# A change to a kernel

A Trainium2 kernel in raw Bass. Each change is traced through the code before it is run; then its result is given, and at the end why.

## The inputs

From the reference program:

~~~python
kernel_name = 'mk_conv_seq_d2_conv_nchw512_r2_0c22c0'
~~~

The reference program's inputs, by name, type and shape:

~~~text
x: float32 [4, 256, 32, 32]
L0_conv_Wb: float32 [256, 256]
L0_conv_Wc: float32 [256, 256]
L0_conv_Wd: float32 [256, 256]
L0_conv_gamma: float32 [1]
L1_conv_gamma: float32 [256]
L1_conv_beta: float32 [256]
L1_conv_wq: float32 [256, 256]
L1_conv_bq: float32 [256]
L1_conv_wk: float32 [256, 256]
L1_conv_bk: float32 [256]
L1_conv_wv: float32 [256, 256]
L1_conv_bv: float32 [256]
L1_conv_wp: float32 [256, 256]
L1_conv_bp: float32 [256]
~~~

## The kernel

This version passes the check below. Parts that the changes do not touch are left out, as marked.

~~~python
from contextlib import ExitStack
import concourse.bass as bass
from concourse import mybir
F32 = mybir.dt.float32
F32R = mybir.dt.float32r
ALU = mybir.AluOpType
ACT = mybir.ActivationFunctionType
AX_X = mybir.AxisListType.X
P = 128
IMAGES = 4
C = 256
KT = C // P
N = 1024
H = 512
NT = N // P
HEADS = 4
HD = C // HEADS
# ... lines 18 to 20 left out
QSCALE = HD ** -0.5
T0_IMAGE = NT
# ... lines 23 to 34 stand in the diff
    2: ["v0", "v1"], 3: ["v2", "v3"], 4: ["prev_out2"], 5: ["prev_out3"],
    6: [("av0", 0, 2)], 7: [("av0", 1, 2)],
# ... lines 37 to 40 left out
    24: [("av5", 0, 2)], 25: [("av5", 1, 2)], 26: ["next_qk2"], 27: ["next_qk3"],
    28: [("av6", 0, 2)], 29: [("av6", 1, 2)], 30: ["next_qk4", "next_qk5"],
# ... lines 43 to 49 stand in the diff
        self.names = [n for n in names if not (first and n.startswith("prev_"))
                      and not (last and n.startswith("next_"))]
        self.base, self.parity, self.first, self.last = base, parity, first, last
    def has(self, name):
        return name in self.names
    def number(self, name):
        return self.base + self.names.index(name)
    def bank(self, name):
        return (self.parity + self.names.index(name)) % 2
# ... lines 59 to 65 stand in the diff
BASE1_LAST = BASE1_MID + (IMAGES - 2) * len(LAYER1)
BASE_EPILOGUE = BASE1_LAST + len(LAYER1) - 8
def plan0(i, last=False):
    return Plan(LAYER0_LAST if last else LAYER0, BASE0 + len(LAYER0) * i, BASE0)
def plan1(i):
    if isinstance(i, int) and i == 0:
        return Plan(LAYER1, BASE1, BASE1, first=True)
# ... lines 73 to 78 stand in the diff
TRANS_CREDIT = 4
SPLIT_CREDIT = 2
GROUP_CREDIT = 6
EVAC_CREDIT = 2
FREE_CREDIT = 1
BQ, BK, BV, BP, GNW, GNB, GAMMA = 0, 2, 4, 6, 8, 10, 12
# ... lines 85 to 90 stand in the diff
def build(nc, x, xT, weights, vecs, out):
    y_dram = nc.dram_tensor("y_scratch", (IMAGES, KT, P, N), F32, kind="Internal").ap()
    ctx = ExitStack()
    with ctx:
        def sb(name, shape, dt=F32, scope=ctx):
            return scope.enter_context(nc.sbuf_tensor(name, shape, dt))
        def sem(name):
            return ctx.enter_context(nc.semaphore(name))
        vec = sb("vec", [P, NVEC])
        bq8 = sb("bq8", [P, 2])
        ident = sb("ident", [P, P])
        gavg = sb("gavg", [P, P])
        gn_mv = sb("gn_mv", [P, IMAGES, KT, 2])
# ... lines 104 to 113 left out
        rowsum = sb("rowsum", [P, 2])
        rsum = sb("rsum", [P, 2])
# ... lines 116 to 122 stand in the diff
        w_hi.update(bc_hi)
        w_lo.update(bc_lo)
        pt_hi = sb("pt_hi", [P, 2, NT, H], F32R)
        pt_lo = sb("pt_lo", [P, 2, NT, H], F32R)
        prob = sb("prob", [P, 2, N])
        h_hi = sb("h_hi", [P, KT, N], F32R)
# ... lines 129 to 152 stand in the diff
        y_res = sb("y_res", [P, 2, H])
        scores = ctx.enter_context(nc.psum_tensor("scores", [P, 2, N], F32))
        trans = ctx.enter_context(nc.psum_tensor("trans", [P, 2, H], F32))
        acc = ctx.enter_context(nc.psum_tensor("acc", [P, 2, H], F32))
        consts_ready = sem("consts_ready")
        vec_loaded = sem("vec_loaded")
        w_loaded = sem("w_loaded")
        w_high = sem("w_high")
        w_split = sem("w_split")
        x_loaded = sem("x_loaded")
        x_high = sem("x_high")
        x_split = sem("x_split")
        xT_loaded = sem("xT_loaded")
        xT_high = sem("xT_high")
        xT_split = sem("xT_split")
        res_loaded = sem("res_loaded")
        y_summed = sem("y_summed")
        y_ready = sem("y_ready")
        y_stored = sem("y_stored")
# ... lines 172 to 180 left out
        acc_high = sem("acc_high")
        acc_evac = sem("acc_evac")
# ... lines 183 to 185 left out
        gn_stats = sem("gn_stats")
        gn_dev_ready = sem("gn_dev_ready")
        gn_affine = sem("gn_affine")
        y_loaded = sem("y_loaded")
        h_full = sem("h_full")
        h_high = sem("h_high")
        h_split = sem("h_split")
        qk_stacked = [sem("qk_stacked0"), sem("qk_stacked1")]
# ... lines 194 to 199 left out
        CHUNK_DMA = 4 * 16
        QK_IMAGE = 4 * CHUNK_DMA
        def image_groups(step):
            return [g if isinstance(g, str) else g[0] for g in step
                    if isinstance(g, str) or g[1] == g[2] - 1]
        def flat(ap):
# ... lines 206 to 211 stand in the diff
        @block.sync
# ... lines 213 to 245 stand in the diff
                r = int(name[-1])
                pair, is_k, half, slot = r // 4, r % 4 >= 2, r % 2, r % 2
                cols = slice(half * H, (half + 1) * H)
                evacuated(plan, name)
                for n in range(2):
                    head, rows = 2 * pair + n, slice(n * HD, (n + 1) * HD)
                    for u in range(2):
                        if is_k:
                            dst, src = k_st[u * HD:(u + 1) * HD, :, head, cols], qk[rows, slot, :, :]
# ... lines 255 to 260 stand in the diff
                    sp.dma_start(y_res[:, o, :], y_dram[i, o, :, half * H:(half + 1) * H]).then_inc(yres_loaded, 16)
            def store(plan, name, i):
# ... lines 263 to 271 stand in the diff
                    sp.wait_ge(h_split, 4 * i + 4)
                    load_y(i + 1)
# ... lines 274 to 291 left out
        def _(pool):
# ... lines 293 to 313 left out
            def norm_chunk(n, c):
                k, half = c // 2, c % 2
                if c == 0:
                    wait_scalar(y_loaded, 16 * n + 16)
                    wait_scalar(gn_affine, n + 1)
                y = y_in[:, k, half, :]
                nc.gpsimd.tensor_scalar(y, y, gn_now[:, k:k + 1], gn_now[:, KT + k:KT + k + 1],
                                        ALU.mult, ALU.add).then_inc(h_full, 1)
            def norm_chunk_low(n, c):
                k, half = c // 2, c % 2
                pool.wait_ge(h_high, 4 * n + c + 1)
                dst = slice(half * H, (half + 1) * H)
                nc.gpsimd.tensor_tensor(h_lo[:, k, dst], y_in[:, k, half, :], h_hi[:, k, dst].bitcast(F32),
                                        ALU.subtract).then_inc(h_split, 1)
            def norm_root(n):
                images = slice(*GN_SETS[n])
                pool.wait_ge(gn_var_ready, n + 1)
                nc.gpsimd.tensor_tensor(gn_root[:, images, :], gn_var[:, images, :], minus_half[:, images, :],
                                        ALU.pow).then_inc(gn_root_ready, 1)
            def norm_step(n, steps, s):
                if s - 1 in steps:
                    norm_chunk_low(n, steps.index(s - 1))
                if s in steps:
                    norm_chunk(n, steps.index(s))
            with pool.Fori(0, IMAGES - 1) as i:
# ... lines 339 to 349 stand in the diff
                pair = (j // 2) % 2
                nc.gpsimd.tensor_tensor(o_lo[:, pair, :], o_sum[:, pair, :],
                                        o_hi[:, pair, :].bitcast(F32), ALU.subtract).then_inc(o_split, 1)
# ... lines 353 to 358 left out
            def image1(i):
                plan = plan1(i)
# ... lines 361 to 366 stand in the diff
            image1(0)
            with pool.Fori(1, IMAGES - 1) as i:
# ... lines 369 to 372 left out
        def _(act):
            act.sem_inc(exp_ready, EXP_CREDIT)
            def wait_acc(number):
                act.wait_ge(acc_done, GROUP_CREDIT + number + 1)
            def exp(t0, t):
                act.wait_ge(max_ready, t0 + t + 1)
                act.wait_ge(transposed, TRANS_CREDIT + 2 * (t0 + t) - 2)
                nc.scalar.activation(prob[:, t % 2, :], scores[:, t % 2, :], ACT.Exp,
                                     bias=negmax[:, t % 2:t % 2 + 1], scale=1.0,
                                     accum_out=rowsum[:, t % 2:t % 2 + 1]).then_inc(exp_ready, 1)
            def trans_high(t0, t, av_before):
                if t % 4 == 0 and av_before is not None:
                    wait_acc(av_before)
                for h in range(2):
                    act.wait_ge(transposed, TRANS_CREDIT + 2 * (t0 + t) + h + 1)
# ... lines 388 to 404 stand in the diff
                nc.scalar.activation(h_hi[:, k, half * H:(half + 1) * H], y_in[:, k, half, :], ACT.Copy)\
# ... lines 406 to 445 stand in the diff
                for j in range(2):
                    ins = nc.scalar.activation(
                        v_st[:, 2 * v + j, :, 0, :],
                        acc[:, plan.bank(name), j * C:(j + 1) * C].rearrange("p (h d) -> p h d", d=HD), ACT.Copy)
                ins.then_inc(acc_high, 1)
            def output_rows(plan, name, i):
# ... lines 452 to 454 left out
                wait_acc(plan.number(name))
                if j % 2 == 0:
                    act.wait_ge(o_split, FREE_CREDIT + 4 * i + max(j // 2 - 1, 0))
                nc.scalar.activation(o_sum[rows, pair, :], acc[HD:2 * HD, plan.bank(name), :], ACT.Identity,
                                     bias=vec[rows, BV + pair:BV + pair + 1], scale=1.0).then_inc(o_part, 1)
                if j % 2:
                    act.wait_ge(acc_evac, EVAC_CREDIT + plan.number(name) + 1)
                    nc.scalar.activation(o_hi[:, pair, :], o_sum[:, pair, :], ACT.Copy).then_inc(o_high, 1)
            def evacuate(plan, step, i):
                for name in image_groups(step):
# ... lines 465 to 469 left out
                        values_high(plan, name)
                    elif name == "prev_av7":
# ... lines 472 to 478 stand in the diff
            def image1(i):
                plan, t1 = plan1(i), T1_BASE + T1_IMAGE * i
# ... lines 481 to 500 left out
        def _(dve):
# ... lines 502 to 519 left out
            def wait_acc(number):
                dve.wait_ge(acc_done, GROUP_CREDIT + number + 1)
# ... lines 522 to 544 left out
            def norm_variance(n, plan):
# ... lines 546 to 548 left out
                wait_acc(plan.number("gn1"))
                dve.wait_ge(acc_evac, EVAC_CREDIT + plan.number("gn0") + 1)
                nc.vector.scalar_tensor_tensor(gn_var[:, images, :], dev, EPS, gn_var[:, images, :],
                                               ALU.add, ALU.add).then_inc(acc_evac, 1)
                dve.wait_ge(acc_evac, EVAC_CREDIT + plan.number("gn1") + 1)
                dve.sem_inc(gn_var_ready, 1)
            def norm_affine(n):
                first, end = GN_SETS[n]
                dve.wait_ge(gn_root_ready, n + 1)
                for m in range(first, end):
                    link(nc.vector.tensor_tensor(gn_scale[:, m, 0:KT], gn_root[:, m, :], vec[:, GNW:GNW + KT],
                                                 ALU.mult))
                    link(nc.vector.tensor_tensor(gn_scale[:, m, KT:2 * KT], gn_mean[:, m, :],
                                                 gn_scale[:, m, 0:KT], ALU.mult))
                    link(nc.vector.tensor_tensor(gn_scale[:, m, KT:2 * KT], vec[:, GNB:GNB + KT],
# ... lines 564 to 589 stand in the diff
                    wait_acc(plan.number(f"y{a}"))
                    nc.vector.scalar_tensor_tensor(y_out[:, a, :], acc[:, plan.bank(f"y{a}"), :],
                                                   vec[:, GAMMA:GAMMA + 1], y_out[:, a, :],
                                                   ALU.mult, ALU.add).then_inc(acc_evac, 1)
                    dve.wait_ge(acc_evac, EVAC_CREDIT + plan.number(f"y{a}") + 1)
                    col = ((i * KT + a % 2) * 2 + a // 2) * 6
                    nc.vector.bn_stats(y_stats[:, bass.ds(col, 6)], y_out[:, a, :]).then_inc(y_ready, 1)
# ... lines 597 to 649 stand in the diff
                for j in range(2):
                    ins = nc.vector.tensor_tensor(
# ... lines 652 to 654 left out
                ins.then_inc(acc_evac, 1)
            def output_add(plan, name, i):
# ... lines 657 to 660 left out
                nc.vector.tensor_tensor(o_sum[rows, pair, :], acc[0:HD, plan.bank(name), :],
                                        o_sum[rows, pair, :], ALU.add).then_inc(acc_evac, 1)
            def result(plan, name, i):
                n = int(name[-1])
                o = n % 2
                wait_acc(plan.number(name))
                dve.wait_ge(yres_loaded, 64 * i + 32 * (n // 2) + 32)
                nc.vector.scalar_tensor_tensor(y_res[:, o, :], acc[:, plan.bank(name), :],
                                               vec[:, BP + o:BP + o + 1], y_res[:, o, :],
                                               ALU.add, ALU.add).then_inc(acc_evac, 1)
# ... lines 671 to 687 left out
            for name in PROLOGUE:
                if name == "gn0":
                    norm_deviations(1, PLAN_PROLOGUE)
                elif name == "gn1":
# ... lines 692 to 698 stand in the diff
            def image1(i):
                plan, t1 = plan1(i), T1_BASE + T1_IMAGE * i
                for s in range(T1_IMAGE):
# ... lines 702 to 704 left out
                        row_max(t1, s + LAG)
                    trans_low(t1, s)
# ... lines 707 to 713 stand in the diff
            image1(IMAGES - 1)
            evacuate(PLAN_EPILOGUE, STEPS_EPILOGUE[0], IMAGES, 0)
        @block.tensor
        def _(pe):
# ... lines 718 to 724 left out
            def bank_free(number):
                pe.wait_ge(acc_evac, number + 1)
            def group(plan, name, pairs, cols=slice(0, H)):
                bank_free(plan.number(name))
                run(acc[:, plan.bank(name), cols], pairs).then_inc(acc_done, 1)
            def evacuated(number):
                pe.wait_ge(acc_evac, EVAC_CREDIT + number + 1)
            def over_k(w, m):
                return [pair for k in range(KT)
                        for pair in products((w(0, k), m(0, k)), (w(1, k), m(1, k)))]
# ... lines 735 to 744 left out
            wb, wc, wd, wq, wk, wv, wp = (w(n) for n in "bcdqkvp")
            abc = lambda part, k, cols: (wk_hi, wk_lo)[part][:, k, cols]
            col = lambda n, size: slice(n * size, (n + 1) * size)
            pe.wait_ge(w_split, 2)
            for ct in range(KT):
                bank_free(ct)
# ... lines 751 to 758 stand in the diff
                group(plan, name, [(gavg[:, :], rhs)], slice(0, (end - first) * KT * width))
            def image0(i, last):
# ... lines 761 to 768 left out
                def values(n):
                    half, ct = n // 2, n % 2
                    if ct == 0:
                        pe.wait_ge(pt_split, SPLIT_CREDIT + 2 * t0 + 8 * (half + 1))
                    group(plan, f"av{n}", [
# ... lines 774 to 821 stand in the diff
                for j in range(2):
                    ins = run(acc[:, plan.bank(name), col(j, C)],
# ... lines 824 to 826 left out
            def values(plan, name, part, parts, t1):
                j = int(name[-1])
                if part == 0:
                    pe.wait_ge(pt_split, SPLIT_CREDIT + 2 * t1 + 8 * (j + 1))
                    bank_free(plan.number(name))
                blocks = range(part * NT // parts, (part + 1) * NT // parts)
                pairs = [(v_st[:, b, j % 4, :, :].rearrange("p v d -> p (v d)"), src[:, j % 2, b, :])
                         for b in blocks for src in (pt_hi, pt_lo)]
                ins = run(acc[:, plan.bank(name), :], pairs, part == 0, part == parts - 1)
                if part == parts - 1:
                    ins.then_inc(acc_done, 1)
# ... lines 838 to 862 left out
            def scores1(i, t1, s):
                head, tile = (s // 4) % 4, 4 * (s // 16) + s % 4
                if s in (0, 8):
                    for slot in range(2):
                        pe.wait_ge(qk_stacked[slot], FREE_CREDIT + QK_IMAGE * i + CHUNK_DMA * (2 if s == 0 else 4))
                pe.wait_ge(exp_ready, t1 + s + 1)
                for mh in range(2):
# ... lines 870 to 876 stand in the diff
                    norm_group(PLAN_PROLOGUE, name, 1, gn_mv, 2)
                elif name == "gn1":
# ... lines 879 to 898 left out
_IN = {"x": "x", "b": "L0_conv_Wb", "c": "L0_conv_Wc", "d": "L0_conv_Wd", "q": "L1_conv_wq",
       "k": "L1_conv_wk", "v": "L1_conv_wv", "p": "L1_conv_wp"}
def kernel(**inputs):
# ... lines 902 to 904 left out
    x = np.ascontiguousarray(inputs["x"])
    arrays = {
# ... lines 907 to 915 stand in the diff
    arrays["in_vecs"] = np.ascontiguousarray(np.concatenate(columns, axis=1))
# ... lines 917 to 922 stand in the diff
~~~

## The check

Each version is built for the chip and then run in the instruction-level simulator with its race detector on. The run must end, and the outputs must be finite and agree with the reference within bounds. A version can fail by a data race, a semaphore race, a deadlock, NaN or inf, wrong values, a read of memory that it has not written, or a refusal by the build. The simulator fills memory that was never written with NaN and refuses most reads of bytes that still belong to an earlier tile. The race detector takes semaphore waits and drains, with what follows from them, as order. Queue order serves between TensorE's matmuls and transposes, except in the row-tile case below; on another engine it does not order a compute instruction's write after an earlier compute instruction's read, whatever the distance. It also counts as data races, when nothing orders them, two engines on one PSUM bank and 32-partition quadrant, reads included; two matmuls from different row tiles of one tiling mode into one bank and quadrant; and two Pool instructions in which different Q7 cores both read or both write the same 16 partitions, the cores being counted from each operand's start partition. A wait on an engine's compute instruction covers its earlier compute instructions. Most reads of SBUF or PSUM bytes last written under another tensor's name are refused, padding included.

## Change 1, to the kernel above

~~~diff
--- before.py
+++ after.py
@@ -23,12 +23,14 @@
 T1_IMAGE = HEADS * NT
 T1_BASE = IMAGES * T0_IMAGE
 LAG = 2
-LAYER0 = ["a0", "a1", "a2", "a3", "av0", "av1", "y0", "y1", "av2", "av3", "y2", "y3"]
-LAYER0_LAST = LAYER0[:4] + ["gn0", "gn1"] + LAYER0[4:]
+FIRST_A = ["a0", "a1", "a2", "a3"]
+LAYER0 = ["av0", "av1", "y0", "y1", "av2", "next_a0", "av3", "next_a1", "y2", "next_a2", "y3", "next_a3"]
+LAYER0_LAST = ["gn0", "gn1", "av0", "av1", "y0", "y1", "av2", "next_qk0", "av3", "next_qk1",
+               "y2", "next_qk2", "y3", "next_qk3"]
 LAYER1 = ["prev_av7", "v0", "v1", "v2", "v3", "prev_out2", "prev_out3", "av0", "av1", "av2", "av3",
           "out0", "av4", "out1", "next_qk0", "next_qk1", "av5", "next_qk2", "next_qk3", "av6",
           "next_qk4", "next_qk5", "next_qk6", "next_qk7"]
-PROLOGUE = ["qk0", "qk1", "gn0", "qk2", "qk3", "gn1", "qk4", "qk5", "qk6", "qk7"]
+PROLOGUE = ["qk4", "qk5", "gn0", "qk6", "qk7", "gn1"]
 EPILOGUE = ["prev_av7", "prev_out2", "prev_out3"]
 STEPS1 = {
     0: [("prev_av7", 0, 2)], 1: [("prev_av7", 1, 2)],
@@ -43,7 +45,9 @@
     31: ["next_qk6", "next_qk7"],
 }
 STEPS_EPILOGUE = {0: [("prev_av7", 0, 2), ("prev_av7", 1, 2), "prev_out2", "prev_out3"]}
-NORM_STEPS0 = [3, 4, 5, 6]
+X_HALVES = 2
+XT_PARTS = 4
+XT_STEPS = [2, 3, 4, 5]
 NORM_STEPS1 = [5, 9, 13, 17]
 class Plan:
     def __init__(self, names, base, parity, first=False, last=False):
@@ -59,7 +63,8 @@
     def until(self, name, kinds):
         return sum(n.removeprefix("prev_").removeprefix("next_").startswith(kinds)
                    for n in self.names[:self.names.index(name) + 1])
-BASE0 = KT
+BASE_A = KT
+BASE0 = BASE_A + len(FIRST_A)
 BASE_PROLOGUE = BASE0 + IMAGES * len(LAYER0) + 2
 BASE1 = BASE_PROLOGUE + len(PROLOGUE)
 BASE1_MID = BASE1 + len(LAYER1) - 3
@@ -73,6 +78,7 @@
     if isinstance(i, int) and i == IMAGES - 1:
         return Plan(LAYER1, BASE1_LAST, BASE1_LAST, last=True)
     return Plan(LAYER1, BASE1_MID + len(LAYER1) * (i - 1), BASE1_MID)
+PLAN_FIRST_A = Plan(FIRST_A, BASE_A, BASE_A)
 PLAN_PROLOGUE = Plan(PROLOGUE, BASE_PROLOGUE, BASE_PROLOGUE)
 PLAN_EPILOGUE = Plan(EPILOGUE, BASE_EPILOGUE, BASE_EPILOGUE)
 EXP_CREDIT = 2
@@ -85,6 +91,7 @@
 NVEC = 13
 GN_SETS = [(0, IMAGES - 1), (IMAGES - 1, IMAGES)]
 WEIGHTS = ["b", "c", "d", "q", "k", "v", "p"]
+LATER_WEIGHTS = WEIGHTS[2:]
 def products(his, los):
     (ah, bh), (al, bl) = his, los
     return [(ah, bh), (al, bh), (ah, bl)]
@@ -116,7 +123,9 @@
         w_hi = {w: sb(f"w{w}_hi", [P, KT, C], F32R) for w in "dqkvp"}
         w_lo = {w: sb(f"w{w}_lo", [P, KT, C], F32R) for w in "dqkvp"}
         start = ExitStack()
-        w_raw = {w: sb(f"w{w}_raw", [P, KT, C], F32, start) for w in WEIGHTS}
+        w_raw = {w: sb(f"w{w}_raw", [P, KT, C], F32, start) for w in "bc"}
+        w_later = sb("w_later", [P, len(LATER_WEIGHTS), KT, C], F32, start)
+        w_raw.update({w: w_later[:, n, :, :] for n, w in enumerate(LATER_WEIGHTS)})
         bc_hi = {w: sb(f"w{w}_hi", [P, KT, C], F32R, start) for w in "bc"}
         bc_lo = {w: sb(f"w{w}_lo", [P, KT, C], F32R, start) for w in "bc"}
         start.close()
@@ -129,24 +138,25 @@
         h_lo = sb("h_lo", [P, KT, N], F32R)
         y_in = sb("y_in", [P, KT, 2, H])
         layer0 = ExitStack()
-        wk_hi = sb("wbc_hi", [P, KT, C], F32R, layer0)
-        wk_lo = sb("wbc_lo", [P, KT, C], F32R, layer0)
+        a_hi = sb("a_hi", [P, KT, N], F32R, layer0)
+        a_lo = sb("a_lo", [P, KT, N], F32R, layer0)
         x_raw = sb("x_raw", [P, KT, N], F32, layer0)
         x_hi = sb("x_hi", [P, KT, N], F32R, layer0)
         x_lo = sb("x_lo", [P, KT, N], F32R, layer0)
+        wk_hi = sb("wbc_hi", [P, KT, C], F32R, layer0)
+        wk_lo = sb("wbc_lo", [P, KT, C], F32R, layer0)
         xT_raw = sb("xT_raw", [P, NT, C], F32, layer0)
+        sb("unused", [P, C * KT * 2], F32, layer0)
         xT_hi = sb("xT_hi", [P, NT, C], F32R, layer0)
         xT_lo = sb("xT_lo", [P, NT, C], F32R, layer0)
-        a_hi = sb("a_hi", [P, KT, N], F32R, layer0)
-        a_lo = sb("a_lo", [P, KT, N], F32R, layer0)
         u_hi = sb("u_hi", [P, KT, H], F32R, layer0)
         u_lo = sb("u_lo", [P, KT, H], F32R, layer0)
         y_out = sb("y_out", [P, 4, H], F32, layer0)
         layer0.close()
         q_st = sb("q_st", [P, HEADS, N], F32R)
         k_st = sb("k_st", [P, 2, HEADS, N], F32R)
+        qk = sb("qk", [P, 2, 2, H], F32R)
         v_st = sb("v_st", [P, NT, HEADS, 2, HD], F32R)
-        qk = sb("qk", [P, 2, 2, H], F32R)
         o_sum = sb("o_sum", [P, 2, H])
         o_hi = sb("o_hi", [P, KT, H], F32R)
         o_lo = sb("o_lo", [P, KT, H], F32R)
@@ -206,6 +216,9 @@
             return ap.rearrange("p a b -> p (a b)")
         def pt_block(buf, half_slot, t, h):
             return buf[:, half_slot, 4 * h:4 * h + 4, (t % 4) * P:(t % 4 + 1) * P]
+        def xT_part(buf, s):
+            n, size = XT_STEPS.index(s), NT // XT_PARTS
+            return buf[:, n * size:(n + 1) * size, :].rearrange("p a b -> p (a b)")
         def qk_bias(r):
             return vec[:, BK + r // 4:BK + r // 4 + 1] if r % 4 >= 2 else bq8[:, r // 4:r // 4 + 1]
         block = ctx.enter_context(nc.Block())
@@ -213,33 +226,16 @@
         def _(sp):
             for s in (y_stored, out_stored, *qk_stacked):
                 sp.sem_inc(s, FREE_CREDIT)
+            for w in "bc":
+                sp.dma_start(w_raw[w][:, :, :], weights[w].rearrange("(k p) c -> p k c", p=P)).then_inc(w_loaded, 16)
+            def load_x(i):
+                for half in range(X_HALVES):
+                    cols = slice(half * H, (half + 1) * H)
+                    sp.dma_start(x_raw[:, :, cols], x[i, :, :, cols].rearrange("k p n -> p k n")).then_inc(x_loaded, 16)
+            load_x(0)
             sp.dma_start(vec[:, :], vecs).then_inc(vec_loaded, 16)
-            for w in WEIGHTS[:2]:
-                sp.dma_start(w_raw[w][:, :, :], weights[w].rearrange("(k p) c -> p k c", p=P)).then_inc(w_loaded, 16)
-            sp.dma_start(x_raw[:, :, :], x[0].rearrange("k p n -> p k n")).then_inc(x_loaded, 16)
-            sp.wait_ge(w_loaded, 2 * 16)
-            for n, w in enumerate(WEIGHTS[2:]):
-                sp.dma_start(w_raw[w][:, :, :], weights[w].rearrange("(k p) c -> p k c", p=P)).then_inc(w_loaded, 16)
-            def load_y(i):
-                sp.dma_start(y_in[:, :, :, :], y_dram[i].rearrange("k p (a n) -> p k a n", a=2)).then_inc(y_loaded, 16)
-            def image0(i, last):
-                plan = plan0(i, last)
-                sp.wait_ge(xT_split, FREE_CREDIT + i)
-                sp.dma_start(xT_raw[:, :, :], xT[i].rearrange("(j p) c -> p j c", p=P)).then_inc(xT_loaded, 16)
-                sp.wait_ge(y_stored, FREE_CREDIT + i * 64)
-                for a in range(4):
-                    sp.dma_start(y_out[:, a, :], x[i, a % 2, :, (a // 2) * H:(a // 2 + 1) * H]).then_inc(res_loaded, 16)
-                if last:
-                    load_y(0)
-                else:
-                    sp.wait_ge(x_split, i + 1)
-                    sp.dma_start(x_raw[:, :, :], x[i + 1].rearrange("k p n -> p k n")).then_inc(x_loaded, 16)
-                for a in range(4):
-                    sp.wait_ge(y_ready, 4 * i + a + 1)
-                    sp.dma_start(y_dram[i, a % 2, :, (a // 2) * H:(a // 2 + 1) * H], y_out[:, a, :]).then_inc(y_stored, 16)
-            with sp.Fori(0, IMAGES - 1) as i:
-                image0(i, False)
-            image0(IMAGES - 1, True)
+            sp.dma_start(w_later[:, :, :, :].rearrange("p w k c -> p (w k) c"),
+                         weights["later"].rearrange("w p c -> p w c")).then_inc(w_loaded, 16)
             def evacuated(plan, name):
                 sp.wait_ge(acc_evac, EVAC_CREDIT + plan.number(name) + 1)
             def restack(plan, name):
@@ -255,6 +251,30 @@
                         else:
                             dst, src = q_st[u * HD:(u + 1) * HD, head, cols], qk[rows, slot, u, :]
                         sp.dma_start(dst.bitcast(F32), src.bitcast(F32)).then_inc(qk_stacked[slot], 16)
+            def load_y(i):
+                sp.dma_start(y_in[:, :, :, :], y_dram[i].rearrange("k p (a n) -> p k a n", a=2)).then_inc(y_loaded, 16)
+            def image0(i, last):
+                plan = plan0(i, last)
+                sp.wait_ge(xT_split, FREE_CREDIT + XT_PARTS * i)
+                sp.dma_start(xT_raw[:, :, :], xT[i].rearrange("(j p) c -> p j c", p=P)).then_inc(xT_loaded, 16)
+                sp.wait_ge(y_stored, FREE_CREDIT + i * 64)
+                for a in range(4):
+                    sp.dma_start(y_out[:, a, :], x[i, a % 2, :, (a // 2) * H:(a // 2 + 1) * H]).then_inc(res_loaded, 16)
+                if last:
+                    load_y(0)
+                else:
+                    sp.wait_ge(x_split, X_HALVES * (i + 1))
+                    load_x(i + 1)
+                for a in range(4):
+                    sp.wait_ge(y_ready, 4 * i + a + 1)
+                    sp.dma_start(y_dram[i, a % 2, :, (a // 2) * H:(a // 2 + 1) * H], y_out[:, a, :]).then_inc(y_stored, 16)
+                    if last and a > 0:
+                        restack(plan, f"next_qk{a - 1}")
+                if last:
+                    restack(plan, "next_qk3")
+            with sp.Fori(0, IMAGES - 1) as i:
+                image0(i, False)
+            image0(IMAGES - 1, True)
             def load_residual(i, half):
                 sp.wait_ge(out_stored, FREE_CREDIT + 64 * i + 32 * half)
                 for o in range(2):
@@ -263,9 +283,9 @@
                 n = int(name[-1])
                 evacuated(plan, name)
                 sp.dma_start(out[i, n % 2, :, (n // 2) * H:(n // 2 + 1) * H], y_res[:, n % 2, :]).then_inc(out_stored, 16)
-            for r in range(8):
+            sp.wait_ge(y_stored, FREE_CREDIT + IMAGES * 64)
+            for r in range(4, 8):
                 restack(PLAN_PROLOGUE, f"qk{r}")
-            sp.wait_ge(y_stored, FREE_CREDIT + IMAGES * 64)
             def image1(i):
                 plan = plan1(i)
                 if not plan.last:
@@ -339,11 +359,12 @@
                 for t in range(T0_IMAGE):
                     normalise(T0_IMAGE * i, t)
             for t in range(T0_IMAGE):
-                if t == 1:
+                if t == 5:
                     norm_root(0)
                 normalise(T0_IMAGE * (IMAGES - 1), t)
-                norm_step(0, NORM_STEPS0, t)
-            norm_root(1)
+            for c in range(4):
+                norm_chunk(0, c)
+                norm_chunk_low(0, c)
             normalise(T1_BASE, 0)
             def pair_low(i, j):
                 pool.wait_ge(o_high, 4 * i + j // 2 + 1)
@@ -361,6 +382,8 @@
                 for s in range(T1_IMAGE):
                     if s + 1 < T1_IMAGE or not plan.last:
                         normalise(T1_BASE + T1_IMAGE * i, s + 1)
+                    if plan.first and s == 0:
+                        norm_root(1)
                     if not plan.last:
                         norm_step(i + 1, NORM_STEPS1, s)
                     outputs(i, [g for g in STEPS1.get(s, []) if plan.has(g if isinstance(g, str) else g[0])])
@@ -388,17 +411,38 @@
                     nc.scalar.activation(pt_block(pt_hi, (t // 4) % 2, t, h),
                                          trans[:, h, :].rearrange("p (j n) -> p j n", n=P),
                                          ACT.Copy).then_inc(pt_high, 1)
-            act.wait_ge(w_loaded, 2 * 16)
-            for n, w in enumerate(WEIGHTS):
-                if n == 2:
-                    act.wait_ge(x_loaded, 16)
-                    nc.scalar.activation(flat(x_hi), flat(x_raw), ACT.Copy).then_inc(x_high, 1)
-                    act.wait_ge(w_loaded, len(WEIGHTS) * 16)
+            def weight_high(w):
                 nc.scalar.activation(flat(w_hi[w]), flat(w_raw[w]), ACT.Copy,
                                      scale=QSCALE if w == "q" else 1.0).then_inc(w_high, 1)
+            def x_part_high(i, half):
+                act.wait_ge(x_loaded, 16 * (X_HALVES * i + X_HALVES))
+                cols = slice(half * H, (half + 1) * H)
+                nc.scalar.activation(x_hi[:, :, cols], x_raw[:, :, cols], ACT.Copy).then_inc(x_high, 1)
+            def high(dst, plan, name):
+                wait_acc(plan.number(name))
+                nc.scalar.activation(dst, acc[:, plan.bank(name), :], ACT.Copy).then_inc(acc_high, 1)
+            def a_high(plan, name):
+                a = int(name[-1])
+                high(a_hi[:, a % 2, (a // 2) * H:(a // 2 + 1) * H], plan, name)
+            act.wait_ge(w_loaded, 2 * 16)
+            weight_high("b")
+            weight_high("c")
+            x_part_high(0, 0)
             for ct in range(KT):
                 wait_acc(ct)
                 nc.scalar.activation(wk_hi[:, ct, :], acc[:, ct, 0:C], ACT.Copy).then_inc(acc_high, 1)
+            x_part_high(0, 1)
+            act.wait_ge(w_loaded, 3 * 16)
+            for name, w in zip(FIRST_A, LATER_WEIGHTS):
+                a_high(PLAN_FIRST_A, name)
+                weight_high(w)
+            weight_high(LATER_WEIGHTS[-1])
+            def chunk_high(plan, name, i):
+                r = int(name[-1])
+                act.wait_ge(qk_stacked[r % 2], FREE_CREDIT + QK_IMAGE * i + CHUNK_DMA * (r // 2))
+                wait_acc(plan.number(name))
+                nc.scalar.activation(qk[:, r % 2, 0, :], acc[:, plan.bank(name), :], ACT.Identity,
+                                     bias=qk_bias(r), scale=1.0).then_inc(acc_high, 1)
             def norm_chunk_high(n, c):
                 k, half = c // 2, c % 2
                 act.wait_ge(h_full, 4 * n + c + 1)
@@ -406,40 +450,35 @@
                     .then_inc(h_high, 1)
             def image0(i, last):
                 plan, t0 = plan0(i, last), T0_IMAGE * i
-                def high(dst, name):
-                    wait_acc(plan.number(name))
-                    nc.scalar.activation(dst, acc[:, plan.bank(name), :], ACT.Copy).then_inc(acc_high, 1)
-                for a in range(4):
-                    high(a_hi[:, a % 2, (a // 2) * H:(a // 2 + 1) * H], f"a{a}")
                 for s in range(T0_IMAGE + LAG):
                     if s == T0_IMAGE:
-                        high(u_hi[:, 0, :], "av0")
-                        high(u_hi[:, 1, :], "av1")
+                        high(u_hi[:, 0, :], plan, "av0")
+                        high(u_hi[:, 1, :], plan, "av1")
                     if s >= LAG:
                         t = s - LAG
                         before = BASE0 + len(LAYER0) * (i - 1) + LAYER0.index("av3" if t >= 4 else "av1")
                         trans_high(t0, t, before)
                     if s < T0_IMAGE:
                         exp(t0, s)
-                    if s == 2:
-                        act.wait_ge(xT_loaded, 16 * i + 16)
-                        nc.scalar.activation(flat(xT_hi), flat(xT_raw), ACT.Copy).then_inc(xT_high, 1)
-                    if s == T0_IMAGE - 1 and not last:
-                        act.wait_ge(x_loaded, 16 * i + 32)
-                        nc.scalar.activation(flat(x_hi), flat(x_raw), ACT.Copy).then_inc(x_high, 1)
-                    if last and s in NORM_STEPS0:
-                        norm_chunk_high(0, NORM_STEPS0.index(s))
-                high(u_hi[:, 0, :], "av2")
-                high(u_hi[:, 1, :], "av3")
+                    if s in XT_STEPS:
+                        if s == XT_STEPS[0]:
+                            act.wait_ge(xT_loaded, 16 * i + 16)
+                        nc.scalar.activation(xT_part(xT_hi, s), xT_part(xT_raw, s), ACT.Copy).then_inc(xT_high, 1)
+                for part in range(4):
+                    if last:
+                        norm_chunk_high(0, part)
+                    elif part < X_HALVES:
+                        x_part_high(i + 1, part)
+                for n in range(4):
+                    if n < 2:
+                        high(u_hi[:, n, :], plan, f"av{n + 2}")
+                    if last:
+                        chunk_high(plan, f"next_qk{n}", 0)
+                    else:
+                        a_high(plan, f"next_a{n}")
             with act.Fori(0, IMAGES - 1) as i:
                 image0(i, False)
             image0(IMAGES - 1, True)
-            def chunk_high(plan, name, i):
-                r = int(name[-1])
-                act.wait_ge(qk_stacked[r % 2], FREE_CREDIT + QK_IMAGE * i + CHUNK_DMA * (r // 2))
-                wait_acc(plan.number(name))
-                nc.scalar.activation(qk[:, r % 2, 0, :], acc[:, plan.bank(name), :], ACT.Identity,
-                                     bias=qk_bias(r), scale=1.0).then_inc(acc_high, 1)
             def values_high(plan, name):
                 v = int(name[-1])
                 wait_acc(plan.number(name))
@@ -472,7 +511,7 @@
                         output_rows(plan, name, i - 1)
                     elif name.startswith("av"):
                         output_rows(plan, name, i)
-            for r in range(8):
+            for r in range(4, 8):
                 chunk_high(PLAN_PROLOGUE, f"qk{r}", 0)
             for t in range(LAG):
                 exp(T1_BASE, t)
@@ -564,26 +603,49 @@
                                                  gn_scale[:, m, KT:2 * KT], ALU.subtract))
             def norm_next(m):
                 nc.vector.tensor_copy(gn_now[:, :], gn_scale[:, m, :]).then_inc(gn_affine, 1)
-            for n, w in enumerate(WEIGHTS):
-                dve.wait_ge(w_high, n + 1)
-                if n == 2:
-                    dve.wait_ge(x_high, 1)
-                    nc.vector.tensor_tensor(flat(x_lo), flat(x_raw), flat(x_hi).bitcast(F32),
-                                            ALU.subtract).then_inc(x_split, 1)
+            def weight_low(w):
+                dve.wait_ge(w_high, WEIGHTS.index(w) + 1)
                 nc.vector.scalar_tensor_tensor(flat(w_lo[w]), flat(w_raw[w]), QSCALE if w == "q" else 1.0,
                                                flat(w_hi[w]).bitcast(F32), ALU.mult, ALU.subtract).then_inc(w_split, 1)
-            dve.wait_ge(vec_loaded, 16)
-            nc.vector.tensor_scalar(bq8[:, :], vec[:, BQ:BQ + 2], QSCALE, None, ALU.mult).then_inc(w_split, 1)
+            def x_part_low(i, half):
+                dve.wait_ge(x_high, X_HALVES * i + half + 1)
+                cols = slice(half * H, (half + 1) * H)
+                nc.vector.tensor_tensor(x_lo[:, :, cols], x_raw[:, :, cols], x_hi[:, :, cols].bitcast(F32),
+                                        ALU.subtract).then_inc(x_split, 1)
+            def low(lo, hi, plan, name, highs):
+                dve.wait_ge(acc_high, highs)
+                nc.vector.tensor_tensor(lo, acc[:, plan.bank(name), :], hi.bitcast(F32),
+                                        ALU.subtract).then_inc(acc_evac, 1)
+            def a_low(plan, name, highs):
+                a = int(name[-1])
+                cols = slice((a // 2) * H, (a // 2 + 1) * H)
+                low(a_lo[:, a % 2, cols], a_hi[:, a % 2, cols], plan, name, highs)
+            weight_low("b")
+            weight_low("c")
+            x_part_low(0, 0)
             for ct in range(KT):
                 dve.wait_ge(acc_high, ct + 1)
                 nc.vector.tensor_tensor(wk_lo[:, ct, :], acc[:, ct, 0:C], wk_hi[:, ct, :].bitcast(F32),
                                         ALU.subtract).then_inc(acc_evac, 1)
+            x_part_low(0, 1)
+            for n, (name, w) in enumerate(zip(FIRST_A, LATER_WEIGHTS)):
+                a_low(PLAN_FIRST_A, name, KT + n + 1)
+                weight_low(w)
+            weight_low(LATER_WEIGHTS[-1])
+            dve.wait_ge(vec_loaded, 16)
+            nc.vector.tensor_scalar(bq8[:, :], vec[:, BQ:BQ + 2], QSCALE, None, ALU.mult).then_inc(w_split, 1)
+            HIGH0 = KT + len(FIRST_A)
+            HIGH_IMAGE0 = 8
+            HIGH_LAYER0 = HIGH0 + HIGH_IMAGE0 * IMAGES
+            def chunk_low(plan, name, highs):
+                r = int(name[-1])
+                dve.wait_ge(acc_high, highs)
+                nc.vector.scalar_tensor_tensor(qk[:, r % 2, 1, :], acc[:, plan.bank(name), :], qk_bias(r),
+                                               qk[:, r % 2, 0, :].bitcast(F32),
+                                               ALU.add, ALU.subtract).then_inc(acc_evac, 1)
             def image0(i, last):
                 plan, t0 = plan0(i, last), T0_IMAGE * i
-                def low(lo, hi, name, n):
-                    dve.wait_ge(acc_high, KT + 8 * i + n)
-                    nc.vector.tensor_tensor(lo, acc[:, plan.bank(name), :], hi.bitcast(F32),
-                                            ALU.subtract).then_inc(acc_evac, 1)
+                highs = HIGH0 + HIGH_IMAGE0 * i
                 def result(a):
                     if a == 0:
                         dve.wait_ge(res_loaded, 64 * i + 64)
@@ -597,53 +659,50 @@
                 if last:
                     dve.wait_ge(y_ready, 4 * (IMAGES - 1))
                     norm_channels(0)
-                for a in range(4):
-                    cols = slice((a // 2) * H, (a // 2 + 1) * H)
-                    low(a_lo[:, a % 2, cols], a_hi[:, a % 2, cols], f"a{a}", a + 1)
-                if last:
-                    norm_deviations(0, plan)
                 for s in range(T0_IMAGE + LAG):
                     if s == T0_IMAGE:
                         recip(t0, s - 1)
-                        low(u_lo[:, 0, :], u_hi[:, 0, :], "av0", 5)
-                        low(u_lo[:, 1, :], u_hi[:, 1, :], "av1", 6)
+                        low(u_lo[:, 0, :], u_hi[:, 0, :], plan, "av0", highs + 1)
+                        low(u_lo[:, 1, :], u_hi[:, 1, :], plan, "av1", highs + 2)
                     if 1 <= s < T0_IMAGE:
                         recip(t0, s - 1)
                     if s < T0_IMAGE:
                         row_max(t0, s)
                     if s >= LAG:
                         trans_low(t0, s - LAG)
-                    if last and s == 0:
+                    if s in XT_STEPS:
+                        dve.wait_ge(xT_high, XT_PARTS * i + XT_STEPS.index(s) + 1)
+                        nc.vector.tensor_tensor(xT_part(xT_lo, s), xT_part(xT_raw, s),
+                                                xT_part(xT_hi, s).bitcast(F32), ALU.subtract).then_inc(xT_split, 1)
+                    if last and s == 2:
+                        norm_deviations(0, plan)
+                    if last and s == 4:
                         norm_variance(0, plan)
-                    if last and s == 2:
+                    if last and s == 6:
                         norm_affine(0)
                         norm_next(0)
-                    if s == 2:
-                        dve.wait_ge(xT_high, i + 1)
-                        nc.vector.tensor_tensor(flat(xT_lo), flat(xT_raw), flat(xT_hi).bitcast(F32),
-                                                ALU.subtract).then_inc(xT_split, 1)
-                    if s == T0_IMAGE - 1 and not last:
-                        dve.wait_ge(x_high, i + 2)
-                        nc.vector.tensor_tensor(flat(x_lo), flat(x_raw), flat(x_hi).bitcast(F32),
-                                                ALU.subtract).then_inc(x_split, 1)
                 result(0)
                 result(1)
-                low(u_lo[:, 0, :], u_hi[:, 0, :], "av2", 7)
-                low(u_lo[:, 1, :], u_hi[:, 1, :], "av3", 8)
-                result(2)
-                result(3)
+                if not last:
+                    for half in range(X_HALVES):
+                        x_part_low(i + 1, half)
+                highs = highs + 2
+                for n in range(4):
+                    if n < 2:
+                        highs = highs + 1
+                        low(u_lo[:, n, :], u_hi[:, n, :], plan, f"av{n + 2}", highs)
+                    else:
+                        result(n)
+                    highs = highs + 1
+                    if last:
+                        chunk_low(plan, f"next_qk{n}", highs)
+                    else:
+                        a_low(plan, f"next_a{n}", highs)
             with dve.Fori(0, IMAGES - 1) as i:
                 image0(i, False)
             image0(IMAGES - 1, True)
             dve.wait_ge(y_ready, 4 * IMAGES)
             norm_channels(1)
-            HIGH_LAYER0 = KT + 8 * IMAGES
-            def chunk_low(plan, name, highs):
-                r = int(name[-1])
-                dve.wait_ge(acc_high, highs)
-                nc.vector.scalar_tensor_tensor(qk[:, r % 2, 1, :], acc[:, plan.bank(name), :], qk_bias(r),
-                                               qk[:, r % 2, 0, :].bitcast(F32),
-                                               ALU.add, ALU.subtract).then_inc(acc_evac, 1)
             def values_low(plan, name, highs):
                 v = int(name[-1])
                 dve.wait_ge(acc_high, highs)
@@ -692,7 +751,6 @@
                     norm_variance(1, PLAN_PROLOGUE)
                 else:
                     chunk_low(PLAN_PROLOGUE, name, HIGH_LAYER0 + PLAN_PROLOGUE.until(name, ("qk",)))
-            norm_affine(1)
             row_max(T1_BASE, 0)
             recip(T1_BASE, 0)
             row_max(T1_BASE, 1)
@@ -707,7 +765,9 @@
                     if s == 1 and not plan.last:
                         dve.wait_ge(h_split, 4 * i + 4)
                         norm_next(i + 1)
-                    evacuate(plan, STEPS1.get(s, []), i, HIGH_LAYER0 + 8 + 12 * i)
+                    if s == 2 and plan.first:
+                        norm_affine(1)
+                    evacuate(plan, STEPS1.get(s, []), i, HIGH_LAYER0 + 4 + 12 * i)
             image1(0)
             with dve.Fori(1, IMAGES - 1) as i:
                 image1(i)
@@ -751,8 +811,21 @@
                 run(acc[:, ct, 0:C], over_k(lambda part, k: wb(part, k, col(ct, P)),
                                             lambda part, k: wc(part, k, slice(0, C)))).then_inc(acc_done, 1)
             pe.wait_ge(consts_ready, 6)
-            pe.wait_ge(w_split, len(WEIGHTS))
             evacuated(1)
+            def a_group(plan, name):
+                a = int(name[-1])
+                group(plan, name, over_k(lambda part, k: abc(part, k, col(a % 2, P)),
+                                         lambda part, k: (x_hi, x_lo)[part][:, k, col(a // 2, H)]))
+            for n, name in enumerate(FIRST_A):
+                if n % 2 == 0:
+                    pe.wait_ge(x_split, n // 2 + 1)
+                a_group(PLAN_FIRST_A, name)
+            h_part = lambda part, k, cols: (h_hi, h_lo)[part][:, k, cols]
+            def chunk(plan, name):
+                r = int(name[-1])
+                wt = wk if r % 4 >= 2 else wq
+                group(plan, name, over_k(lambda part, k: wt(part, k, col(r // 4, P)),
+                                         lambda part, k: h_part(part, k, col(r % 2, H))))
             def norm_group(plan, name, n, src, width):
                 first, end = GN_SETS[n]
                 rhs = src[:, first:end].rearrange("p i k v -> p (i k v)" if width == 2 else "p i k -> p (i k)")
@@ -774,48 +847,51 @@
                         pair for j in range(NT)
                         for pair in products((xT_hi[:, j, col(ct, P)], pt_hi[:, half, j, :]),
                                              (xT_lo[:, j, col(ct, P)], pt_lo[:, half, j, :]))])
-                def result(half):
-                    evacuated(plan.number(f"av{2 * half + 1}"))
-                    for o in range(2):
-                        group(plan, f"y{2 * half + o}", over_k(
-                            lambda part, k: wd(part, k, col(o, P)),
-                            lambda part, k: (u_hi, u_lo)[part][:, k, :]))
-                pe.wait_ge(x_split, i + 1)
-                for a in range(4):
-                    half, ct = a // 2, a % 2
-                    group(plan, f"a{a}", over_k(
-                        lambda part, k: abc(part, k, col(ct, P)),
-                        lambda part, k: (x_hi, x_lo)[part][:, k, col(half, H)]))
-                if last:
-                    pe.wait_ge(gn_stats, KT * GN_SETS[0][1])
-                    norm_group(plan, "gn0", 0, gn_mv, 2)
+                def result(n):
+                    if n % 2 == 0:
+                        evacuated(plan.number(f"av{n + 1}"))
+                    if n == 0:
+                        pe.wait_ge(w_split, len(WEIGHTS) + 1)
+                    group(plan, f"y{n}", over_k(
+                        lambda part, k: wd(part, k, col(n % 2, P)),
+                        lambda part, k: (u_hi, u_lo)[part][:, k, :]))
                 for s in range(T0_IMAGE + LAG):
+                    if s == 0:
+                        evacuated(plan.base - 3)
+                    if s == 4:
+                        evacuated(plan.base - 1)
                     if s < T0_IMAGE:
-                        if s % 4 == 0:
-                            evacuated(plan.number(f"a{2 * (s // 4) + 1}"))
                         scores0(s)
-                    if last and s == 0:
+                    if last and s == 2:
+                        pe.wait_ge(gn_stats, KT * GN_SETS[0][1])
+                        norm_group(plan, "gn0", 0, gn_mv, 2)
+                    if last and s == 4:
                         pe.wait_ge(gn_dev_ready, 1)
                         norm_group(plan, "gn1", 0, gn_sqdev, 1)
                     if s >= LAG:
                         transpose_tile(t0, s - LAG)
                     if s == T0_IMAGE - 1:
-                        pe.wait_ge(xT_split, FREE_CREDIT + i + 1)
+                        pe.wait_ge(xT_split, FREE_CREDIT + XT_PARTS * (i + 1))
                         values(0)
                         values(1)
                 result(0)
-                values(2)
-                values(3)
                 result(1)
+                for n in range(4):
+                    if n < 2:
+                        values(n + 2)
+                    else:
+                        result(n)
+                    if last:
+                        if n == 0:
+                            pe.wait_ge(h_split, 4)
+                        chunk(plan, f"next_qk{n}")
+                    else:
+                        if n == 0:
+                            pe.wait_ge(x_split, X_HALVES * (i + 2))
+                        a_group(plan, f"next_a{n}")
             with pe.Fori(0, IMAGES - 1) as i:
                 image0(i, False)
             image0(IMAGES - 1, True)
-            h_part = lambda part, k, cols: (h_hi, h_lo)[part][:, k, cols]
-            def chunk(plan, name):
-                r = int(name[-1])
-                wt = wk if r % 4 >= 2 else wq
-                group(plan, name, over_k(lambda part, k: wt(part, k, col(r // 4, P)),
-                                         lambda part, k: h_part(part, k, col(r % 2, H))))
             def project_v(plan, name):
                 v = int(name[-1])
                 bank_free(plan.number(name))
@@ -870,7 +946,6 @@
                     ins = run(scores[:, s % 2, col(mh, H)],
                               [(q_st[:, head, col(tile, P)], k_st[:, part, head, col(mh, H)]) for part in range(2)])
                 ins.then_inc(scores_ready, 1)
-            pe.wait_ge(h_split, 4)
             for name in PROLOGUE:
                 if name == "gn0":
                     pe.wait_ge(gn_stats, KT * IMAGES)
@@ -907,9 +982,10 @@
         "in_x": x.reshape(IMAGES, KT, P, N),
         "in_xT": np.ascontiguousarray(x.reshape(IMAGES, C, N).transpose(0, 2, 1)),
     }
-    for w in WEIGHTS:
-        a = np.asarray(inputs[_IN[w]])
-        arrays[f"in_w{w}"] = np.ascontiguousarray(a if w in "bc" else a.T)
+    for w in "bc":
+        arrays[f"in_w{w}"] = np.ascontiguousarray(inputs[_IN[w]])
+    arrays["in_wlater"] = np.ascontiguousarray(
+        np.stack([np.asarray(inputs[_IN[w]]).T for w in LATER_WEIGHTS]).reshape(-1, P, C))
     columns = [np.asarray(inputs[n]).reshape(KT, P).T for n in (
         "L1_conv_bq", "L1_conv_bk", "L1_conv_bv", "L1_conv_bp", "L1_conv_gamma", "L1_conv_beta")]
     columns.append(np.broadcast_to(np.asarray(inputs["L0_conv_gamma"]).reshape(1, 1), (P, 1)))
@@ -917,6 +993,6 @@
     nc = bacc.Bacc("TRN2", target_bir_lowering=False, num_devices=1)
     t = {n: nc.dram_tensor(n, a.shape, F32, kind="ExternalInput").ap() for n, a in arrays.items()}
     out = nc.dram_tensor("out_0", (IMAGES, KT, P, N), F32, kind="ExternalOutput").ap()
-    build(nc, t["in_x"], t["in_xT"], {w: t[f"in_w{w}"] for w in WEIGHTS}, t["in_vecs"], out)
+    build(nc, t["in_x"], t["in_xT"], {w: t[f"in_w{w}"] for w in ("b", "c", "later")}, t["in_vecs"], out)
     r = run_bass_kernel_spmd(nc, [arrays], core_ids=[0])
     return r.results[0]["out_0"].reshape(IMAGES, C, 32, 32)
~~~

### Trace

1. Hunks in order.
- Plans: FIRST_A (4 groups), LAYER0 (12), LAYER0_LAST (14), PROLOGUE (6); X_HALVES, XT_PARTS and XT_STEPS replace NORM_STEPS0.
- BASE_A = 2 and BASE0 = 6; PLAN_FIRST_A and LATER_WEIGHTS are new.
- SBUF: one `w_later`; the layer0 scope is reordered, with `unused`; `qk` moves before `v_st`.
- `xT_part` helper.
- SP: b, c, two x halves, vec and w_later are issued with no wait between them; the last image restacks qk0 to qk3.
- Pool: `norm_root(0)` at t = 5, norm chunks after the loop, `norm_root(1)` in image1.
- ACT and DVE: weights, x and xT in parts, next_a or next_qk at the image end, new acc_high counts.
- PE: first a groups up front, next groups interleaved, waits moved.
- Host: the stacked `in_wlater`.

2. Numbers and banks. FIRST_A takes numbers 2 to 5 and image 0 starts at 6. Images 0 to 2 take 12 each, so the last starts at 42 and, with 14 entries, ends at 56. `BASE_PROLOGUE = BASE0 + IMAGES * len(LAYER0) + 2` gives 6 + 48 + 2 = 56. Every base is even, so banks alternate without a jump.

3. acc_high counts. The wk copies give 2 and FIRST_A gives 4, so HIGH0 = 6. An image adds av0, av1, av2, next 0, av3, next 1, next 2, next 3, which is 8. DVE uses +1 and +2, then 3 and 4, 5 and 6, 7, 8. HIGH_LAYER0 = 38, and the prologue adds qk4 to qk7, matching `HIGH_LAYER0 + 4`.

4. Scope overlap, counted from the end of y_in in KiB. a_hi 0-8, a_lo 8-16, x_raw 16-24, x_hi 24-32, x_lo 32-40, wk 40-44, xT_raw 44-52, unused 52-56, xT_hi/xT_lo 56-72, u 72-80, y_out 80-88. Later names: q_st 0-16, k_st 16-48, qk 48-56, v_st 56-72. Can qk be written while image 3 still runs? It covers xT_raw and `unused`. Reads of xT_raw end at s = 5, and ACT writes qk after the acc_done of next_qk0, which PE reaches past `pe.wait_ge(xT_split, FREE_CREDIT + XT_PARTS * (i + 1))`. The xT_hi and xT_lo still read by values(2) and values(3) lie outside it. q_st lands on a_hi/a_lo, last read by scores0; restack waits for the evacuation of next_qk0, which follows those matmuls in PE order.

5. Do the early restacks deadlock? SP does store 0, store 1, restack 0, store 2, restack 1, store 3, restack 2, restack 3. ACT's chunk 2 needs qk_stacked[0] at 1 + 64, from restack 0, which needs only y1 and qk0. Chunk 3 needs restack 1, behind y_ready of y2. DVE runs result(2) before chunk_low of qk2, so y2 comes first. There is no cycle.

6. GroupNorm in the last image. PE issues gn0 at s = 2 before transpose 0, and DVE takes deviations at the end of its s = 2. PE's gn1 at s = 4 waits for that. DVE variance is at its s = 4, Pool's root comes before normalise 5, and DVE's affine at s = 6 follows recip 5. Pool's root does not need recip 5, so no cycle arises.

7. x and a buffers. `sp.wait_ge(x_split, X_HALVES * (i + 1))` is 2, 4, 6 for i = 0, 1, 2: DVE has finished both halves and ACT's reads precede them. ACT's x_hi write in image i follows its earlier wait on the av1 group, which PE issues after `scores0(7)`, the last reader. `evacuated(plan.base - 3)` is a1 (number 3) for i = 0, and next_a2 for i > 0, which covers next_a1. ACT waits for 32 on x_loaded, the sum of both halves; the next halves are gated by x_split. That sum is exact.

8. Does the same hold for w_loaded? The removed lines were:
`sp.wait_ge(w_loaded, 2 * 16)`
between the b/c loads and the other five. Now SP issues b (+16 on w_loaded), c (+16), `load_x(0)` (x_loaded), vec (vec_loaded) and w_later with `.then_inc(w_loaded, 16)`. None of these lines waits; `load_x` contains only dma_start calls. Three DMAs, 48 in all, are therefore in flight on w_loaded at once.

9. The reader is ACT's `act.wait_ge(w_loaded, 2 * 16)`, followed by `weight_high("b")` and `weight_high("c")`. The value 32 can be made of b's 16 plus c's 16, or of c's 16 plus w_later's 16, or of mixtures such as 15 + 15 + 2. The Trainium skill's DMA page says that completion is not FIFO per issuing engine, that each participating engine posts its own +1, and that two DMAs in flight sharing one semaphore let a wait pass before the earlier one has landed. w_later being larger and issued last makes the bad mixture less likely in time but orders nothing.

10. Is there another gate that holds w_later back, or ACT forward? SP's first wait after these issues is in image0, `sp.wait_ge(xT_split, ...)`, after w_later. ACT has no other wait before weight_high("b"), and x_loaded is waited only afterwards. So the suspicion stands: different increments can meet this wait. The second wait, `3 * 16`, takes the full sum and is sound.

11. Remaining places. PE's result(0) waits `w_split` at 8, covering seven weights and bq8; PE's first two a groups need only x_split 1. w_later overlays pt_hi; its DVE reads precede row_max, which gates exp and through it trans_high. The DRAM view `(10, 128, 256)` to `p w c` agrees with w_later's `(w k)` merge. The four load_x and res_loaded style sums elsewhere are gated before the next increments.

12. Weighing. Layout, numbering and counts hold. The one fault is w_loaded, at the first ACT wait of the kernel, independent of later schedule. In a simulated timing b and c may well land first and give right values, so the expected report is of the wait itself, not of numbers or a stale read. A data race on w_raw is the second reading of the same fault. The forecast is a semaphore race.

Verdict before the run: it fails with a semaphore race (chance of passing: 10 in 100).

### Result

The version failed with a semaphore race.

~~~text
SemaphoreRace: Activation (I-949) waits for semaphore $102 w_loaded >= 32, which can be met by SP (I-56) (incremented it to 16), SP (I-57) (incremented it to 32) and also by SP (I-57) (incremented it to 32), SP (I-61) (incremented it to 48): on hardware the wait may pass after either.
~~~

## Trying a fix

Steps 8 to 10 found this fault. In the message, I-56 and I-57 are the loads of b and c, I-61 is that of `w_later`, and I-949 is ACT's wait for 32. `w_later` must issue after that count, without holding back `load_x(0)` or `vec`.

~~~diff
--- before.py
+++ after.py
@@ -235,4 +235,5 @@
             load_x(0)
             sp.dma_start(vec[:, :], vecs).then_inc(vec_loaded, 16)
+            sp.wait_ge(w_loaded, 2 * 16)
             sp.dma_start(w_later[:, :, :, :].rearrange("p w k c -> p (w k) c"),
                          weights["later"].rearrange("w p c -> p w c")).then_inc(w_loaded, 16)
~~~

With the wait, `w_later` can add to `w_loaded` only after the 32 of b and c, so ACT's first wait has one meaning and its wait for 48 stays the full sum. SP waits there on two DMAs already issued, so no deadlock arises. No count, number or space changes. The remaining risk is a second fault in the new layer 0 schedule or its overlaid buffers; the printed waits cover the cases recounted. Chance of passing: 85 in 100.

The patched version passed the check.

The run confirms that, with the wait back before `w_later`, the check finds no race, deadlock or wrong value; the patched version was not run on a chip. The fault is cured with more order than needed: the overlap of `w_later` with b and c is given up, and SP's later loads wait too, where a semaphore of its own for `w_later` would leave them free. No other printed place shows the same slip.

## Why change 1 failed

The rule is the message's, and the DMA page of the Trainium skill supports it: when DMAs in flight share a semaphore, a wait for less than their full sum does not show which of them landed. Before the change, SP's own wait for 32 kept every later increment behind those of b and c. A chip could be harmed: `weight_high("b")` or `weight_high("c")` may read bytes that have not landed (not run).

The trace in hindsight. The forecast before the change was run was right, and steps 8 to 10 decided it.

Three side steps are loose. Step 2, "Every base is even": this holds for the layer-0 and prologue bases and for `BASE1` (62), but `BASE1_MID` is 83, `BASE1_LAST` 131 and `BASE_EPILOGUE` 147; the banks still alternate, because each plan's parity follows its base. Step 4, "It covers xT_raw and `unused`": `qk` at 48-56 KiB covers only 48-52 of `xT_raw`'s 44-52. Step 11, "first two a groups need only x_split 1": they also stand behind `consts_ready` 6 and `evacuated(1)`.

Step 11 on `row_max` rests on left-out lines. The patched version keeps the layout, the counts and the early restacks, so the doubts of steps 3 to 6 are settled for the check.

To carry over. When a change drops a wait between DMAs that increment one semaphore, add up every increment that can now be in flight and test each wait below that full sum. Such a wait is safe only if each increment that it does not count is ordered after the wait, or after the increments that it counts; otherwise it does not show which transfer landed.
